# A change to a kernel

A Trainium2 kernel in raw Bass. Each change is traced through the code before it is run; then its result is given, and at the end why.

## The inputs

From the reference program:

~~~python
kernel_name = 'mk_gnn_preln_d2_gnn_r8_5fbe4b'
~~~

The reference program's inputs, by name, type and shape:

~~~text
x: float32 [1250, 512]
src: int32 [40000]
dst: int32 [40000]
edge_attr_512: float32 [40000, 512]
L0_gnn_Wm: float32 [512, 512]
L0_gnn_bm: float32 [512]
L0_gnn_Wu: float32 [512, 1024]
L0_gnn_bu: float32 [512]
L0_gnn_gamma: float32 [512]
L0_gnn_beta: float32 [512]
L1_gnn_W1: float32 [512, 1024]
L1_gnn_b1: float32 [1024]
L1_gnn_W2: float32 [1024, 512]
L1_gnn_b2: float32 [512]
L1_gnn_eps: float32 [1]
~~~

## The kernel

This version passes the check below. Parts that the changes do not touch are left out, as marked.

~~~python
from contextlib import ExitStack
import concourse.bass as bass
from concourse import mybir
F32 = mybir.dt.float32
F32R = mybir.dt.float32r
BF16 = mybir.dt.bfloat16
I32 = mybir.dt.int32
U16 = mybir.dt.uint16
ALU = mybir.AluOpType
ACT = mybir.ActivationFunctionType
AX = mybir.AxisListType
P = 128
SUB = 4
SLOTS = 4
HOTS = 3
SUM_HOTS = 3
TURNS = 2
W = 22
# ... lines 19 to 27 stand in the diff
    HID = W1.shape[1]
    NT = -(-N // P)
    NP = NT * P
    TAIL = N - (NT - 1) * P
    FC = D // P
    KC = HID // P
    GE = SUB * P
    NG = -(-E // GE)
    ETAIL = E - (NG - 1) * GE
    GP = NG + 1
    HB = NT
    KW = HB * W
    AW = NP + W
    SWD = NP + QUAD
    QS = [(0, 512), (512, 512), (1024, 256)]
    NQ = len(QS)
# ... lines 44 to 49 stand in the diff
    H0_AT = list(range(2, 2 + NT))
# ... lines 51 to 62 stand in the diff
    PIECE_AT = FULL + 2
    DEG_AT = PIECE_AT + 6
# ... lines 65 to 68 left out
    assert IN_LOOP <= 2 * NT and HAS_AT + NT <= NG and DEG_AT < OUT_AT
    DEG_BANK = 2
    CHUNK_BANK = [0, 1, 4, 5]
    at = [-(-nc.sbuf_base // 64) * 64]
    def place(name, shape, dt, offset=None):
# ... lines 74 to 79 left out
        return nc.alloc_sbuf_tensor_at(name, shape, dt, offset=offset), offset
    X, x_at = place("X", [P, NT, D], F32)
# ... lines 82 to 84 left out
    A16, a16_at = place("A16", [P, HB, AW], U16)
    aggT, agg_at = place("aggT", [P, FC, SWD], F32)
# ... lines 87 to 90 left out
    WuN, _ = place("WuN", [P, FC, 2 * D], F32, agg_at)
# ... lines 92 to 113 left out
    dst_f, valid, big, hi_f, srel, lo_f, key, tmpf = [place("g_" + name, [P, GE], F32, arc_at + n * GE * 4)[0] for n, name in enumerate(g_names)]
    dst_i, _ = place("dst_i", [P, GE], I32, arc_at + 8 * GE * 4)
    src_i, _ = place("src_i", [P, GE], I32, arc_at + 9 * GE * 4)
# ... lines 117 to 123 left out
    idxT = {n: place("T_" + n, [P, SUB, GP], F32)[0] for n in ("srel", "lo", "hi", "dE")}
# ... lines 125 to 135 left out
    iotaF, _ = place("iotaF", [P, P], F32)
    iotaP, _ = place("iotaP", [P, 256, 2], BF16)
    ident, _ = place("ident", [P, P], F32)
    gammaB, _ = place("gammaB", [P, D], F32)
    buB, bu_at = place("buB", [P, D], F32)
# ... lines 141 to 146 left out
    bmC, _ = place("bmC", [P, FC], F32)
    b1C, _ = place("b1C", [P, KC], F32)
    epsC, epsC_at = place("epsC", [P, 1], F32)
    eps1, _ = place("eps1", [P, 1], F32)
    warm, _ = place("warm", [P, 1], F32, epsC_at)
    m4, _ = place("m4", [P, 4], F32)
    offs, _ = place("offs", [P, 4], U16)
    offrow, _ = place("offrow", [1, NG * 4], U16)
# ... lines 155 to 172 left out
    assert at[0] <= nc.sbuf_usable_end, at[0] - nc.sbuf_usable_end
    ctx = ExitStack()
    with ctx:
        ps = ctx.enter_context(nc.psum_tensor("ps", [P, 8, 512], F32))
        def sem(name):
            return ctx.enter_context(nc.semaphore(name))
# ... lines 179 to 185 stand in the diff
        consts = sem("consts")
        conv = sem("conv")
        counts_done = sem("counts_done")
        deg_mm = sem("deg_mm")
        counts_zero = sem("counts_zero")
        ct_done = sem("ct_done")
# ... lines 192 to 199 left out
        g_ready = sem("g_ready")
        gen_add = sem("gen_add")
# ... lines 202 to 208 stand in the diff
        h1T_mm = sem("h1T_mm")
        h1_ready = sem("h1_ready")
# ... lines 211 to 219 left out
        lo_ready = sem("lo_ready")
        hotK_ready = sem("hotK_ready")
# ... lines 222 to 228 stand in the diff
        low0_ready = sem("low0_ready")
        most_ready = sem("most_ready")
        nb2_ready = sem("nb2_ready")
        nb_ready = sem("nb_ready")
        o_aggr = sem("o_aggr")
# ... lines 234 to 240 stand in the diff
        piece_ready = sem("piece_ready")
        prep = sem("prep")
# ... lines 243 to 248 left out
        small_in = sem("small_in")
# ... lines 250 to 253 left out
        sums_zero = sem("sums_zero")
# ... lines 255 to 263 left out
        ve_ready = sem("ve_ready")
        w1_in = sem("w1_in")
# ... lines 266 to 272 stand in the diff
        x1_ready = sem("x1_ready")
        x1_stats = sem("x1_stats")
        x_in = sem("x_in")
# ... lines 276 to 278 left out
        ea_in = [sem(f"ea_in{s}") for s in range(SLOTS)]
        xt_in = [sem(f"xt_in{i}") for i in range(TB)]
        block = ctx.enter_context(nc.Block())
        edge_g = edge[0:(NG - 1) * GE, :].rearrange("(g h p j) d -> g p h j d", h=2, p=P, j=2)
        edge_tail = edge[(NG - 1) * GE:E, :].rearrange("(p j) d -> p j d", j=2)
        TP = ETAIL // 2
        GEN = NG * (1 + HB)
        @block.sync
        def _(sp):
            sp.wait_ge(pads_set, 2)
            for t, a in ((dst_i, dst), (src_i, src)):
                sp.dma_start(t[0:NG - 1, :], a[0:(NG - 1) * GE].rearrange("(g e) -> g e", e=GE)).then_inc(idx_in, 16)
# ... lines 291 to 304 stand in the diff
                if n < NG - 1:
# ... lines 306 to 316 stand in the diff
                                sp.dma_start(genE[:].rearrange("p (h j) d -> p h j d", h=2),
                                             edge_g[bass.ds(g, 1)].rearrange("g p h j d -> (g p) h j d")).then_inc(gen_ea_in, 16)
# ... lines 319 to 322 left out
            sp.dma_start(betaB[:], beta.rearrange("(a d) -> a d", a=1).broadcast_to([P, D])).then_inc(late_in, 16)
            sp.wait_ge(deg_step, 3 + NT)
            sp.dma_start(b2B[:], b2.rearrange("(a d) -> a d", a=1).broadcast_to([P, D])).then_inc(late_in, 16)
# ... lines 326 to 339 left out
            for b in range(NT):
                rows = P if b < NT - 1 else TAIL
                sp.wait_ge(y_done, b + 1)
                sp.dma_start(out[b * P:b * P + rows, :], U[0:rows, b, :]).then_inc(stored, 16)
            sp.wait_ge(stored, 16 * NT)
        @block.gpsimd
# ... lines 346 to 369 stand in the diff
                pool.wait_ge(hi0_ready, b + 1)
                pool.wait_ge(hT_mm, b + 1)
                nc.gpsimd.tensor_tensor(Hl[:, b, :], X[:, b, :], Hh[:, b, :].bitcast(F32), ALU.subtract).then_inc(low0_ready, 1)
            def add_sums_of(n):
                _, loaded = nc.values_load_multi_w_load_instructions(
                    offrow[0:1, n * 4:n * 4 + 2].bitcast(I32), engines=(mybir.EngineType.Pool,), min_val=0, max_val=(NP << 16) - 1,
                    skip_runtime_bounds_check_because="a pair of least indices of nodes")
                for half, first in enumerate((loaded[0] & 0xFFFF, loaded[0] >> 16)):
                    first = nc.s_assert_within(first, 0, NP - 1, skip_runtime_bounds_check_because="each is the least of indices of nodes")
                    cols = aggT[:, :, bass.ds(first, W)]
                    if half == 0:
                        pool.wait_ge(turned_out, n + 1)
                    if n > 0 or half > 0:
                        pool.wait_ge(early_step, n * 2 + half)
                    sums = turned_sums[n % TURNS][:].rearrange("p (f q) -> p f q", f=FC)[:, :, half * QUAD:half * QUAD + W]
                    nc.gpsimd.tensor_tensor(cols, sums, cols, ALU.add).then_inc(early_step, 1)
            pool.wait_ge(offs_in, 16)
            pool.wait_ge(sums_zero, 1)
# ... lines 388 to 406 left out
            with pool.Fori(0, NT) as b:
                t = U[:, bass.ds(b, 1), :]
                nc.gpsimd.tensor_tensor(t, t, b2B[:].rearrange("p (a d) -> p a d", a=1), ALU.add).then_inc(res_step, 1)
                pool.wait_ge(res_step, b * 3 + 1)
                nc.gpsimd.tensor_tensor(t, t, Hh[:, bass.ds(b, 1), :].bitcast(F32), ALU.add).then_inc(res_step, 1)
                pool.wait_ge(res_step, b * 3 + 2)
# ... lines 413 to 419 stand in the diff
                nc.scalar.copy(Wu1T[:, k, :] if k < FC else Wu2T[:, k - FC, :], ps[:, 6 + n % 2, :]).then_inc(wuT_done, 1)
# ... lines 421 to 432 stand in the diff
                    act.wait_ge(turned, n - TURNS + 1)
                nc.scalar.copy(packed_sums[n % TURNS][:], ps[:, n % 2, 0:D // 2]).then_inc(packed_out, 1)
            def turned_copy(n):
# ... lines 436 to 438 left out
                nc.scalar.copy(turned_sums[n % TURNS][:], ps[:, 2 + n % 2, 0:D // 2]).then_inc(turned_out, 1)
            def h0(b):
                if b == 0:
                    act.wait_ge(nb_ready, 1)
                nc.scalar.activation(X[:, b, :], X[:, b, :], ACT.Relu, bias=nb0[:, b:b + 1], scale=rs0[:, b:b + 1]).then_inc(h0_ready, 1)
            def transposed_h0(b):
                act.wait_ge(hT_mm, b + 1)
                nc.scalar.copy(U[:, b, :], ps[:, ASIDE_BANK["transpose", b], :]).then_inc(hT_done, 1)
# ... lines 447 to 455 stand in the diff
                    act.wait_ge(add_step, 2 * NG)
                if q == 1:
                    act.wait_ge(piece_mm, c + 1)
                if q == 2:
                    act.wait_ge(piece_mm, 2 * NT)
# ... lines 461 to 469 stand in the diff
                if 0 < n <= EARLY:
                    turned_copy(n - 1)
                if n - 1 in ASIDE:
# ... lines 473 to 480 stand in the diff
                    if H0_AT[b] == n:
                        h0(b)
                    if HH_AT[b] == n:
# ... lines 484 to 490 stand in the diff
            for i in range(NG - CONV_AT, len(PIECES)):
                piece_conv(i)
# ... lines 493 to 496 left out
            with act.If(large > COUNT_MAX):
                for c in range(NT):
                    ins = nc.scalar.copy(AR[:, c, :], A16[:, c, 0:NP])
                ins.then_inc(extra_conv, 1)
                act.wait_ge(extra_add, NQ)
            def full_conv(c):
                nc.scalar.copy(AR[:, c, :], A16[:, c, 0:NP]).then_inc(conv, 1)
            def h0_again(b):
# ... lines 505 to 507 left out
                nc.scalar.activation(h0t[b % TB][:], xt[b % TB][:], ACT.Relu, bias=nb0[:, b:b + 1], scale=rs0[:, b:b + 1]).then_inc(h0t_ready, 1)
# ... lines 509 to 511 left out
            def h1(b):
                act.wait_ge(nb2_ready, b + 1)
                act.wait_ge(piece_mm, 2 * NT + b + 1)
                nc.scalar.activation(X[:, b, :], U[:, b, :], ACT.Relu, bias=nb[:, b:b + 1], scale=rs2[:, b:b + 1]).then_inc(h1_ready, 1)
            def h1_high(b):
                act.wait_ge(h1_ready, b + 1)
                nc.scalar.copy(Hh[:, b, :], X[:, b, :]).then_inc(hi1_ready, 1)
            def h1T(b):
                act.wait_ge(h1T_mm, b + 1)
                act.wait_ge(c_mm, b + 1)
                nc.scalar.activation(aggT[:, :, b * P:(b + 1) * P], ps[:, 6 + b % 2, :].rearrange("p (f n) -> p f n", f=FC),
                                     ACT.Copy, scale=eps1[:, 0:1]).then_inc(h1T_done, 1)
# ... lines 524 to 536 left out
            def hidden(start, cols, n):
                for k in range(KC):
                    act.wait_ge(hid_mm, n * KC + k + 1)
                    nc.scalar.activation(hid[:, k, bass.ds(start, cols)], ps[:, CHUNK_BANK[k % 4], 0:cols], ACT.Relu,
                                         bias=b1C[:, k:k + 1]).then_inc(hid_done, 1)
# ... lines 542 to 545 left out
        def _(dve):
            V = nc.vector
            count = [0]
            def step(ins):
                count[0] += 1
                ins.then_inc(prep, 1)
                dve.wait_ge(prep, count[0])
            V.memset(ps[:, 0:2, 0:256], 0.0).then_inc(banks_zero, 1)
            dve.wait_ge(consts, 2)
            V.tensor_scalar(ident[:], iotaF[:], pid[:, 0:1], None, ALU.is_equal).then_inc(ident_ready, 1)
            dve.wait_ge(idx_in, 64)
            G = slice(0, NG)
            def halves(t):
# ... lines 559 to 588 stand in the diff
                n1 = idxT["srel"][:, :, n:n + 1].broadcast_to([P, SUB, W])
                V.tensor_tensor(oneD[n % SUM_HOTS][:], iotaF[:, 0:W].rearrange("p (a n) -> p a n", a=1).broadcast_to([P, SUB, W]), n1,
                                ALU.is_equal).then_inc(hotD_ready, 1)
            def pair_hots(p, hot, width, name, ready):
                if p >= HOTS:
                    dve.wait_ge(counts_done, 2 * (p - HOTS + 1))
                groups = min(2, NG - 2 * p)
                halves_of = 2 * groups
                iota = iotaP[:, 0:width].rearrange("p (a c) j -> p a c j", a=1).broadcast_to([P, halves_of, width, 2])
                mine = pairT[name][:, 2 * p:2 * p + groups].rearrange("p g h (a j) -> p (g h) a j", a=1).broadcast_to([P, halves_of, width, 2])
                V.tensor_tensor(hot[p % HOTS][:, 0:groups].rearrange("p g h c j -> p (g h) c j"), iota, mine, ALU.is_equal).then_inc(ready, 1)
            def key_hots(p):
                pair_hots(p, oneK, KW, "key", hotK_ready)
            def source_hots(p):
                pair_hots(p, oneS, P, "lo", hotS_ready)
# ... lines 604 to 609 left out
            def add_counts(m, half, first):
                cols = A16[:, :, bass.ds(first, W)]
                if half == 0:
                    dve.wait_ge(counts_done, m + 1)
                if m > 0 or half > 0:
                    dve.wait_ge(add_step, m * 2 + half)
                V.tensor_tensor(cols, ps[:, 4 + m % 2, half * KW:(half + 1) * KW].rearrange("p (h w) -> p h w", w=W), cols, ALU.add).then_inc(add_step, 1)
            def turn_blocks(n):
# ... lines 618 to 622 left out
                V.transpose(turned_sums[n % TURNS][:], ps[:, n % 2, 0:D // 2]).then_inc(blocks_turned, 1)
            def add_sums_of(n, half, first):
                cols = aggT[:, :, bass.ds(first, W)]
                if half == 0:
                    dve.wait_ge(blocks_turned, n + 1 - EARLY)
                if n == EARLY and half == 0:
                    dve.wait_ge(early_step, 2 * EARLY)
                else:
                    dve.wait_ge(sum_step, (n - EARLY) * 2 + half)
                sums = turned_sums[n % TURNS][:].rearrange("p (h k w) -> p h k w", h=2, w=QUAD)[:, half, :, 0:W]
                V.tensor_tensor(cols, sums, cols, ALU.add).then_inc(sum_step, 1)
            def bias_out():
# ... lines 635 to 640 stand in the diff
                if c > 1:
                    dve.wait_ge(fold_step, c - 1)
                here = A16[:, c, 0:NP]
# ... lines 644 to 646 left out
                before = A16[:, 0, 0:NP] if c == 1 else acc[:]
                V.tensor_tensor(Dsum[:] if c == HB - 1 else acc[:], before, here, ALU.add).then_inc(fold_step, 1)
            def degrees():
                dve.wait_ge(deg_mm, 1)
                V.tensor_reduce(most1_f[0:1, 0:1], ps[0:1, DEG_BANK, 256:256 + P], AX.X, ALU.max).then_inc(most_ready, 1)
# ... lines 652 to 657 left out
            def has_bias(b):
# ... lines 659 to 662 left out
                V.scalar_tensor_tensor(U[:, b, :], cbB[:], has[:, b:b + 1], U[:, b, :], ALU.mult, ALU.add).then_inc(deg_step, 1)
            def piece_out(q, f):
# ... lines 665 to 675 stand in the diff
            for b in range(NT):
                V.bn_stats(stats[:, b, :], X[:, b, :]).then_inc(ln0, 1)
# ... lines 678 to 681 left out
            V.tensor_scalar(ve[:], mv[:, :, 1], EPS, None, ALU.add).then_inc(ve_ready, 1)
            dve.wait_ge(offs_in, 16)
# ... lines 684 to 691 stand in the diff
                    turn_blocks(n - 1)
# ... lines 693 to 695 left out
                for m in COUNTS[n]:
                    first = count_first
                    add_counts(m, 0, first[0])
                    ahead = m // 2 + HOTS - 1
# ... lines 700 to 715 left out
                if n == 2:
                    dve.wait_ge(rs_ready, 1)
                    V.scalar_tensor_tensor(nb0[:], mv[:, :, 0], -1.0, rs0[:], ALU.mult, ALU.mult).then_inc(nb_ready, 1)
                if n - 1 in ASIDE:
                    kind, k = ASIDE[n - 1]
# ... lines 721 to 727 left out
                if n == FOLD_AT + HB // 2:
                    dve.wait_ge(fold_step, HB - 1)
                    V.tensor_reduce(most[:], Dsum[:], AX.X, ALU.max).then_inc(fold_step, 1)
                if n == DEG_AT:
                    degrees()
                if HAS_AT <= n < HAS_AT + NT:
# ... lines 734 to 743 stand in the diff
                            with dve.Fori(0, NG) as g:
                                dve.wait_ge(gen_mm, b * GEN + g + 1)
                                for j in range(SUB):
                                    last = V.tensor_scalar(genD[:, j, :], iotaF[:], idxT["dE"][:, j, bass.ds(g, 1)], None, ALU.is_equal)
                                last.then_inc(gen_hot, 1)
                                dve.wait_ge(gen_mm, b * GEN + g + 2)
                                V.tensor_tensor(aggT[:, :, bass.ds(b * P, P)], ps[:, 7, :].rearrange("p (f n) -> p f n", f=FC),
                                                aggT[:, :, bass.ds(b * P, P)], ALU.add).then_inc(gen_add, 1)
                                dve.wait_ge(gen_add, b * GEN + g + 1)
                            with dve.Fori(0, HB) as h:
                                V.tensor_scalar(idxT["hit"][:, :, 0:NG], idxT["hi"][:, :, 0:NG], 0.0, None, ALU.is_equal).then_inc(gen_step, 1)
                                with dve.Fori(0, NG) as g:
                                    dve.wait_ge(gen_step, b * (2 * HB + 2) + h * 2 + 1)
                                    dve.wait_ge(gen_mm, b * GEN + NG + h * NG + g + 1)
                                    for j in range(SUB):
                                        V.tensor_scalar(genS[:, j, :], iotaP[:, 0:P, 0], idxT["lo"][:, j, bass.ds(g, 1)], None, ALU.is_equal)
                                        last = V.tensor_scalar(genK[:, j, :], iotaP[:, 0:P, 0], idxT["dE"][:, j, bass.ds(g, 1)],
                                                               idxT["hit"][:, j, bass.ds(g, 1)], ALU.is_equal, ALU.mult)
                                    last.then_inc(gen_hot, 1)
                                    dve.wait_ge(gen_mm, b * GEN + NG + h * NG + g + 2)
                                    V.tensor_tensor(A16[:, bass.ds(h, 1), bass.ds(b * P, P)], ps[:, 7, 0:P].rearrange("p (a d) -> p a d", a=1),
                                                    A16[:, bass.ds(h, 1), bass.ds(b * P, P)], ALU.add).then_inc(gen_add, 1)
                                    dve.wait_ge(gen_add, b * GEN + NG + h * NG + g + 1)
                                V.tensor_scalar(idxT["hi"][:, :, 0:NG], idxT["hi"][:, :, 0:NG], -1.0, None, ALU.add).then_inc(gen_step, 1)
                                dve.wait_ge(gen_step, b * (2 * HB + 2) + h * 2 + 2)
                            V.tensor_scalar(idxT["hi"][:, :, 0:NG], idxT["hi"][:, :, 0:NG], float(HB), None, ALU.add).then_inc(gen_step, 1)
                            V.tensor_scalar(idxT["dE"][:, :, 0:NG], idxT["dE"][:, :, 0:NG], float(-P), None, ALU.add).then_inc(gen_step, 1)
                            dve.wait_ge(gen_step, (b + 1) * (2 * HB + 2))
# ... lines 772 to 781 left out
            def extra(layer):
                done = layer * NQ * NT
                for q, (start, cols) in enumerate(QS):
                    for c in range(NT):
# ... lines 786 to 788 left out
                        V.tensor_tensor(rest[:, 0:cols], A16[:, c, start:start + cols], AR[:, c, start:start + cols].bitcast(F32), ALU.subtract).then_inc(extra_ready, 1)
# ... lines 790 to 838 left out
            def x1_variance(b):
                dve.wait_ge(x1_aggr, b + 1)
                V.tensor_scalar(ve2[:, b:b + 1], mv2[:, b, 1:2], EPS, None, ALU.add).then_inc(ve2_ready, 1)
            def shift(b):
                dve.wait_ge(rs2_ready, b + 1)
                V.scalar_tensor_tensor(nb[:, b:b + 1], mv2[:, b, 0:1], -1.0, rs2[:, b:b + 1], ALU.mult, ALU.mult).then_inc(nb2_ready, 1)
            def low_h1(b):
                dve.wait_ge(hi1_ready, b + 1)
                dve.wait_ge(h1T_mm, b + 1)
                V.tensor_tensor(Hl[:, b, :], X[:, b, :], Hh[:, b, :].bitcast(F32), ALU.subtract).then_inc(split1, 1)
            dve.wait_ge(late_in, 48)
# ... lines 850 to 873 left out
            for b in range(NT):
                dve.wait_ge(y_mm, b + 1)
                dve.wait_ge(res_step, 3 * b + 3)
                rows = P if b < NT - 1 else TAIL
                V.tensor_tensor(U[0:rows, b, :], ps[0:rows, 6 + b % 2, :], U[0:rows, b, :], ALU.add).then_inc(y_done, 1)
        @block.tensor
# ... lines 880 to 918 stand in the diff
                s, h = n % SLOTS, n % SUM_HOTS
                pe.wait_ge(hotD_ready, n + 1)
                pe.wait_ge(ea_in[s], 16 * (n // SLOTS + 1))
                if 2 <= n < EARLY + 2:
                    pe.wait_ge(packed_out, n - 1)
                elif n >= 2:
                    pe.wait_ge(blocks_turned, n - 1 - EARLY)
                if n < EARLY:
                    for j in range(2):
                        for g in range(2):
                            for q in range(2):
                                rows = (q * 2 + g) * QUAD
                                data = ea[s][:, g * 2 + j, :].rearrange("p (c q d) -> p q c d", c=2, q=2)[:, q]
                                to = ps[rows:rows + W, n % 2, 0:256]
                                last = T.matmul(to.rearrange("p (c d) -> p c d", c=2), oneD[h][:, g * 2 + j, :], data,
                                                start=j == 0, stop=j == 1)
                else:
                    for g in range(2):
                        for j in range(2):
                            data = ea[s][:, g * 2 + j, :].rearrange("p (k q e) -> p q k e", k=FC, q=FC)
                            for q in range(FC):
                                to = ps[q * QUAD:q * QUAD + W, n % 2, g * P:(g + 1) * P]
# ... lines 941 to 960 left out
            def degree_products():
                pe.wait_ge(fold_step, HB)
# ... lines 963 to 971 left out
            def u1(b, first):
                pe.wait_ge(hT_done, b + 1)
                for f in range(first, first + 2):
                    last = T.matmul(ps[:, ASIDE_BANK["u1", b], :], U[:, b, f * P:(f + 1) * P], Wu1T[:, f, :], start=f == 0, stop=f == FC - 1)
                if first == 2:
                    last.then_inc(u1_mm, 1)
            def bank_free(what):
                kind, k = what
                if kind == "product" and k < FC:
# ... lines 981 to 988 stand in the diff
                    pe.wait_ge(u1_done, k + 1)
            def aside(kind, k):
                order = ASIDE_ORDER.index((kind, k))
                if order >= 2:
# ... lines 993 to 1002 stand in the diff
                    u1(k, 0)
            def bank(chunk, f, cols):
                if chunk == "A":
                    return ps[:, CHUNK_BANK[f], 0:cols]
                first = {"B": 2, "C": 6, "E": 2, "D": 0}[chunk]
                return ps[:, first + f // 2, (f % 2) * 256:(f % 2) * 256 + cols]
            NODES = {"A": QS[0], "D": QS[2], "E": QS[2], "B": (QS[1][0], 256), "C": (QS[1][0] + 256, 256)}
            def piece(i):
# ... lines 1011 to 1019 left out
                start, cols = QS[q]
                for f in range(FC):
# ... lines 1022 to 1026 left out
                    to = bank("D", f, cols) if q == 2 else ps[:, 4 + f, 0:cols]
# ... lines 1028 to 1031 left out
            for n in range(NG):
# ... lines 1033 to 1039 left out
                if n - 1 in U_AT:
                    u1(U_AT.index(n - 1), 2)
                if n in ASIDE:
                    aside(*ASIDE[n])
                if n == GEN_AT:
                    pe.wait_ge(prep, PREP_ALL)
                    uncovered = pe.value_load(nunc[0:1, 0:1], min_val=0, max_val=2 * E)
# ... lines 1047 to 1052 stand in the diff
                                pe.wait_ge(gen_ea_in, 16 * (b * NG + g) + 16)
                                pe.wait_ge(gen_hot, b * GEN + g + 1)
                                for f in range(FC):
                                    for j in range(SUB):
                                        last = T.matmul(ps[:, 7, f * P:(f + 1) * P], genE[:, j, f * P:(f + 1) * P], genD[:, j, :], start=j == 0, stop=j == SUB - 1)
                                last.then_inc(gen_mm, 1)
                            with pe.Fori(0, HB * NG) as g:
# ... lines 1060 to 1068 left out
            def extra(layer):
                done = layer * NQ * NT
                for q, (start, cols) in enumerate(QS):
                    if q > 0:
                        pe.wait_ge(extra_add, layer * NQ + q)
                    for c in range(NT):
                        pe.wait_ge(extra_ready, done + q * NT + c + 1)
                        for f in range(FC):
                            to, rows = ps[:, CHUNK_BANK[f], 0:cols], slice(f * P, (f + 1) * P)
# ... lines 1078 to 1087 left out
            def times_A(b, chunk):
                pe.wait_ge(split1, b + 1)
                pe.wait_ge(conv, b + 1)
                start, cols = NODES[chunk]
                for f in range(FC):
                    to, rows = bank(chunk, f, cols), slice(f * P, (f + 1) * P)
# ... lines 1094 to 1193 left out
    for i, (shape, dtype) in enumerate(_OUTS):
# ... lines 1195 to 1199 left out
~~~

## The check

Each version is built for the chip and then run in the instruction-level simulator with its race detector on. The run must end, and the outputs must be finite and agree with the reference within bounds. A version can fail by a data race, a semaphore race, a deadlock, NaN or inf, wrong values, a read of memory that it has not written, or a refusal by the build. The simulator fills memory that was never written with NaN and refuses most reads of bytes that still belong to an earlier tile.

## Change 1, to the kernel above

~~~diff
--- before.py
+++ after.py
@@ -19,9 +19,10 @@
 QUAD = 32
 EPS = 1e-5
 COUNT_MAX = 4096
-PREP_OFFS = 9
-PREP_KEYS = 16
-PREP_ALL = 18
+PREP_SPANS = 4
+PREP_KEYS = 11
+PREP_OFFS = 15
+PREP_ALL = 17
 def gnn_kernel(nc, x, src, dst, edge, Wm, bm, Wu, bu, gamma, beta, W1, b1, W2, b2, eps, out):
     N, D = x.shape
     E = edge.shape[0]
@@ -44,6 +45,7 @@
     WU_ORDER = list(range(FC, 2 * FC)) + list(range(FC))
     assert ETAIL % 2 == 0 and ETAIL <= GE // 2 and D == GE and FC == 4 and sum(n for _, n in QS) == NP
     assert len(QS) == 3 and QS[2][1] * 2 == 512 and KW <= 256 and NT == 10
+    EAGER = 2
     COUNTED = [min(NG, (4 * (n + 1) + 2) // 3) for n in range(NG)]
     COUNTS = [list(range(COUNTED[n - 1] if n else 0, COUNTED[n])) for n in range(NG)]
     FULL = COUNTED.index(NG)
@@ -51,12 +53,13 @@
     T_AT = [4, 5, 6, 10, 11, 15, 16, 20, 21, 25]
     U_AT = [7, 12, 17, 22, 27, 32, 37, 42, 47, 52]
     HH_AT = [FULL - 3 + b for b in range(NT)]
-    ASIDE = {0: ("product", FC - 1), 1: ("product", FC), 2: ("indices", 3), 3: ("indices", 4)}
+    ASIDE = {n: ("product", EAGER + n) for n in range(FC + 1 - EAGER)}
     ASIDE |= {T_AT[b]: ("transpose", b) for b in range(NT)} | {U_AT[b]: ("u1", b) for b in range(NT)}
-    ASIDE_ORDER = [("product", k) for k in range(FC - 1)] + [ASIDE[n] for n in sorted(ASIDE)]
+    ASIDE_ORDER = [("product", k) for k in range(EAGER)] + [ASIDE[n] for n in sorted(ASIDE)]
     ASIDE_BANK = {what: 6 + n % 2 for n, what in enumerate(ASIDE_ORDER)}
     GEN_AT = 29
-    assert len(ASIDE) == 4 + 2 * NT and U_AT[-1] + 2 < FULL and GEN_AT not in ASIDE and GEN_AT - 1 not in ASIDE
+    SMALL_AT = 16
+    assert len(ASIDE) == FC + 1 - EAGER + 2 * NT and U_AT[-1] + 2 < FULL and GEN_AT not in ASIDE and GEN_AT - 1 not in ASIDE
     EARLY = FULL + 1
     FOLD_AT = FULL + 1
     CONV_AT = FULL + 1
@@ -179,7 +182,9 @@
         add_step = sem("add_step")
         agg_done = sem("agg_done")
         banks_zero = sem("banks_zero")
+        bm_in = sem("bm_in")
         bmB_done = sem("bmB_done")
+        bu_in = sem("bu_in")
         c_mm = sem("c_mm")
         cb_done = sem("cb_done")
         centered = sem("centered")
@@ -202,7 +207,10 @@
         gen_ea_in = sem("gen_ea_in")
         gen_hot = sem("gen_hot")
         gen_mm = sem("gen_mm")
+        gen_out = sem("gen_out")
+        gen_prep = sem("gen_prep")
         gen_step = sem("gen_step")
+        gen_turned = sem("gen_turned")
         h0_ready = sem("h0_ready")
         h0t_ready = sem("h0t_ready")
         h1T_done = sem("h1T_done")
@@ -222,7 +230,6 @@
         ident_ready = sem("ident_ready")
         idxT_done = sem("idxT_done")
         idxT_mm = sem("idxT_mm")
-        idxT_out = sem("idxT_out")
         idx_in = sem("idx_in")
         late_in = sem("late_in")
         ln0 = sem("ln0")
@@ -234,7 +241,6 @@
         o_stats = sem("o_stats")
         o_sum = sem("o_sum")
         offs_in = sem("offs_in")
-        outside_ready = sem("outside_ready")
         pads_set = sem("pads_set")
         past_large = sem("past_large")
         piece_mm = sem("piece_mm")
@@ -266,7 +272,7 @@
         w2_in = sem("w2_in")
         wm_in = sem("wm_in")
         wu1_in = sem("wu1_in")
-        wu2_in = sem("wu2_in")
+        wu2_in = [sem(f"wu2_in{half}") for half in range(2)]
         wuT_done = sem("wuT_done")
         wuT_mm = sem("wuT_mm")
         x1_aggr = sem("x1_aggr")
@@ -291,14 +297,6 @@
                 sp.dma_start(t[NG - 1:NG, 0:ETAIL], a[(NG - 1) * GE:E].rearrange("(g e) -> g e", g=1)).then_inc(idx_in, 16)
             sp.dma_start(WuN[:, :, 0:D], Wu[:, 0:D].rearrange("(o p) i -> p o i", p=P)).then_inc(wu1_in, 16)
             sp.dma_start(WmN[:], Wm.rearrange("(m p) i -> p m i", p=P)).then_inc(wm_in, 16)
-            sp.wait_ge(pads_set, 3)
-            sp.dma_start(X[:, 0:NT - 1, :], x[0:(NT - 1) * P, :].rearrange("(b p) d -> p b d", p=P)).then_inc(x_in, 16)
-            sp.dma_start(X[0:TAIL, NT - 1, :], x[(NT - 1) * P:N, :]).then_inc(x_in, 16)
-            sp.dma_start(buB[:], bu.rearrange("(a d) -> a d", a=1).broadcast_to([P, D])).then_inc(small_in, 16)
-            sp.dma_start(bmC[:], bm.rearrange("(m p) -> p m", p=P), allow_slow_non_contiguous=True).then_inc(small_in, 16)
-            sp.dma_start(b1C[:], b1.rearrange("(k p) -> p k", p=P), allow_slow_non_contiguous=True).then_inc(small_in, 16)
-            sp.dma_start(epsC[:], eps.rearrange("(a d) -> a d", a=1).broadcast_to([P, 1])).then_inc(small_in, 16)
-            sp.dma_start(gammaB[:], gamma.rearrange("(a d) -> a d", a=1).broadcast_to([P, D])).then_inc(late_in, 16)
             for n in range(NG):
                 if n >= SLOTS:
                     sp.wait_ge(sums_done, n - SLOTS + 1)
@@ -306,11 +304,24 @@
                     sp.dma_start(ea[n % SLOTS][:].rearrange("p (h j) d -> p h j d", h=2), edge_g[n]).then_inc(ea_in[n % SLOTS], 16)
                 else:
                     sp.dma_start(ea[n % SLOTS][0:TP, 0:2, :], edge_tail).then_inc(ea_in[n % SLOTS], 16)
+                if n == 1:
+                    sp.wait_ge(pads_set, 3)
+                    sp.dma_start(X[:, 0:NT - 1, :], x[0:(NT - 1) * P, :].rearrange("(b p) d -> p b d", p=P)).then_inc(x_in, 16)
+                    sp.dma_start(X[0:TAIL, NT - 1, :], x[(NT - 1) * P:N, :]).then_inc(x_in, 16)
+                    sp.dma_start(bmC[:], bm.rearrange("(m p) -> p m", p=P), allow_slow_non_contiguous=True).then_inc(bm_in, 16)
+                if n == SLOTS - 1:
+                    sp.dma_start(buB[:], bu.rearrange("(a d) -> a d", a=1).broadcast_to([P, D])).then_inc(bu_in, 16)
+                if n == SMALL_AT:
+                    sp.dma_start(b1C[:], b1.rearrange("(k p) -> p k", p=P), allow_slow_non_contiguous=True).then_inc(small_in, 16)
+                if n == SMALL_AT + 4:
+                    sp.dma_start(epsC[:], eps.rearrange("(a d) -> a d", a=1).broadcast_to([P, 1])).then_inc(small_in, 16)
+                if n == SMALL_AT + 8:
+                    sp.dma_start(gammaB[:], gamma.rearrange("(a d) -> a d", a=1).broadcast_to([P, D])).then_inc(late_in, 16)
                 if n == GEN_AT + 2:
                     sp.wait_ge(prep, PREP_ALL)
-                    sp.wait_ge(idxT_out, 2)
                     uncovered = sp.value_load(nunc[0:1, 0:1], min_val=0, max_val=2 * E)
                     with sp.If(uncovered > 0):
+                        sp.wait_ge(gen_turned, 2)
                         with sp.Fori(0, NT) as b:
                             with sp.Fori(0, NG - 1) as g:
                                 sp.wait_ge(gen_mm, b * GEN + g + 1)
@@ -346,24 +357,16 @@
         def _(pool):
             nc.gpsimd.memset(dst_i[:], NP - 1).then_inc(pads_set, 1)
             nc.gpsimd.memset(src_i[:], 0).then_inc(pads_set, 1)
-            nc.gpsimd.memset(X[:, NT - 1, :], 0.0).then_inc(pads_set, 1)
             nc.gpsimd.iota(iotaF[:], [[1, P]], base=0, channel_multiplier=0, allow_small_or_imprecise_dtypes=True).then_inc(consts, 1)
             nc.gpsimd.iota(pid[:], [[1, 1]], base=0, channel_multiplier=1, allow_small_or_imprecise_dtypes=True).then_inc(consts, 1)
-            nc.gpsimd.iota(iotaP[:], [[1, 256], [0, 2]], base=0, channel_multiplier=0, allow_small_or_imprecise_dtypes=True).then_inc(consts, 1)
             nc.gpsimd.memset(mhalf[:], -0.5).then_inc(consts, 1)
             nc.gpsimd.memset(onesF[:], 1.0).then_inc(consts, 1)
             nc.gpsimd.memset(offs[:], 0).then_inc(consts, 1)
-            nc.gpsimd.memset(A16[:].bitcast(I32), 0).then_inc(counts_zero, 1)
-            pool.wait_ge(small_in, 64)
+            nc.gpsimd.memset(X[:, NT - 1, :], 0.0).then_inc(pads_set, 1)
+            nc.gpsimd.iota(iotaP[:], [[1, 256], [0, 2]], base=0, channel_multiplier=0, allow_small_or_imprecise_dtypes=True).then_inc(consts, 1)
+            pool.wait_ge(bm_in, 16)
             nc.gpsimd.tensor_copy(bmB[:], bmC[:].rearrange("p (m a) -> p m a", a=1).broadcast_to([P, FC, P])).then_inc(bmB_done, 1)
-            G = slice(0, NG)
-            pool.wait_ge(prep, PREP_KEYS)
-            nc.gpsimd.tensor_scalar(valid[G, :], dst_f[G, :], 1.0, None, ALU.add).then_inc(outside_ready, 1)
-            pool.wait_ge(outside_ready, 1)
-            nc.gpsimd.tensor_tensor(big[G, :], valid[G, :], big[G, :], ALU.mult).then_inc(outside_ready, 1)
-            pool.wait_ge(outside_ready, 2)
-            nc.gpsimd.tensor_scalar(big[G, :], big[G, :], 1.0, None, ALU.subtract).then_inc(outside_ready, 1)
-            pool.wait_ge(consts, 4)
+            pool.wait_ge(consts, 3)
             pool.wait_ge(ve_ready, 1)
             nc.gpsimd.tensor_tensor(rs0[:], ve[:], mhalf[:], ALU.pow).then_inc(rs_ready, 1)
             def low_h0(b):
@@ -413,7 +416,9 @@
                 nc.gpsimd.tensor_tensor(t, t, Hl[:, bass.ds(b, 1), :].bitcast(F32), ALU.add).then_inc(res_step, 1)
         @block.scalar
         def _(act):
-            act.dma_start(WuN[:, :, D:], Wu[:, D:].rearrange("(o p) i -> p o i", p=P)).then_inc(wu2_in, 16)
+            for half in range(2):
+                cols = slice(D + half * D // 2, D + (half + 1) * D // 2)
+                act.dma_start(WuN[:, :, cols], Wu[:, cols].rearrange("(o p) i -> p o i", p=P)).then_inc(wu2_in[half], 16)
             def wuT(n):
                 k = WU_ORDER[n]
                 act.wait_ge(wuT_mm, n + 1)
@@ -421,12 +426,15 @@
             def product_out(k):
                 act.wait_ge(ct_mm, k + 1)
                 nc.scalar.copy(CT[:, k, :], ps[:, ASIDE_BANK["product", k], :]).then_inc(ct_done, 1)
+            def zero_counts(first, last):
+                words = A16[:, first:last, :].bitcast(F32)
+                nc.scalar.activation(words, iotaF[:, 0:1].rearrange("p (a b) -> p a b", a=1).broadcast_to(list(words.shape)), ACT.Copy,
+                                     scale=0.0).then_inc(counts_zero, 1)
+            act.wait_ge(consts, 1)
+            zero_counts(0, HB // 2)
             for n in range(2 * FC):
                 wuT(n)
-            act.wait_ge(consts, 1)
-            nc.scalar.activation(aggT[:], iotaF[:, 0:1].rearrange("p (a b) -> p a b", a=1).broadcast_to([P, FC, SWD]), ACT.Copy, scale=0.0).then_inc(sums_zero, 1)
-            act.wait_ge(prep, PREP_OFFS)
-            act.dma_start(offrow[:].rearrange("a (g k) -> a g k", k=4), offs[0:NG, :]).then_inc(offs_in, 16)
+            zero_counts(HB // 2, HB)
             def packed_copy(n):
                 act.wait_ge(sums_done, n + 1)
                 if n >= TURNS:
@@ -447,9 +455,6 @@
             def high_h0(b):
                 act.wait_ge(h0_ready, b + 1)
                 nc.scalar.copy(Hh[:, b, :], X[:, b, :]).then_inc(hi0_ready, 1)
-            def indices_out(q, name):
-                act.wait_ge(idxT_mm, q + 1)
-                nc.scalar.copy(idxT[name][:, :, 0:NG], ps[:, ASIDE_BANK["indices", q], 0:SUB * GP].rearrange("p (j g) -> p j g", j=SUB)[:, :, 0:NG]).then_inc(idxT_out, 1)
             def piece_conv(i):
                 q, c = PIECES[i]
                 if i == 0:
@@ -461,9 +466,11 @@
                 start, cols = QS[q]
                 nc.scalar.copy((ARd if q == 2 else ARc)[:, c, :], A16[:, c, start:start + cols]).then_inc(piece_ready, 1)
             product_out(0)
-            act.wait_ge(consts, 5)
-            product_out(1)
-            product_out(2)
+            act.wait_ge(prep, PREP_OFFS)
+            act.dma_start(offrow[:].rearrange("a (g k) -> a g k", k=4), offs[0:NG, :]).then_inc(offs_in, 16)
+            nc.scalar.activation(aggT[:], iotaF[:, 0:1].rearrange("p (a b) -> p a b", a=1).broadcast_to([P, FC, SWD]), ACT.Copy, scale=0.0).then_inc(sums_zero, 1)
+            for k in range(1, EAGER):
+                product_out(k)
             for n in range(NG):
                 if n < EARLY:
                     packed_copy(n)
@@ -473,8 +480,6 @@
                     kind, k = ASIDE[n - 1]
                     if kind == "product" and k < FC:
                         product_out(k)
-                    elif kind == "indices":
-                        indices_out(k, ("hi", "dE")[k - 3])
                     elif kind == "transpose":
                         transposed_h0(k)
                 for b in range(NT):
@@ -484,7 +489,7 @@
                         high_h0(b)
                 if CONV_AT <= n < CONV_AT + 2 * NT:
                     piece_conv(n - CONV_AT)
-            act.wait_ge(small_in, 64)
+            act.wait_ge(small_in, 32)
             nc.scalar.activation(eps1[:], epsC[:], ACT.Copy, bias=1.0).then_inc(eps_ready, 1)
             act.wait_ge(eps_ready, 1)
             nc.scalar.activation(warm[:], onesF[:], ACT.Gelu).then_inc(eps_ready, 1)
@@ -559,30 +564,31 @@
                 return t[G, :].rearrange("g (h p) -> g h p", h=2)
             step(V.tensor_copy(dst_f[G, :], dst_i[G, :]))
             step(V.tensor_reduce(m4[G, 0:2], halves(dst_f), AX.X, ALU.min))
-            dve.wait_ge(consts, 6)
+            step(V.tensor_tensor(halves(srel), halves(dst_f), m4[G, 0:2].rearrange("g (h a) -> g h a", a=1).broadcast_to([NG, 2, GE // 2]), ALU.subtract))
+            step(V.tensor_scalar(hi_f[G, :].bitcast(I32), src_i[G, :], 7, None, ALU.logical_shift_right))
+            assert count[0] == PREP_SPANS
+            step(V.tensor_scalar(src_i[G, :], src_i[G, :], P - 1, None, ALU.bitwise_and))
+            step(V.tensor_copy(hi_f[G, :], hi_f[G, :].bitcast(I32)))
+            step(V.scalar_tensor_tensor(key[G, :], hi_f[G, :], float(W), srel[G, :], ALU.mult, ALU.add))
+            step(V.tensor_scalar(tmpf[G, :], srel[G, :], float(W), 4096.0, ALU.is_ge, ALU.mult))
+            step(V.tensor_tensor(key[G, :], key[G, :], tmpf[G, :], ALU.add))
+            step(V.tensor_copy(lo_f[G, :], src_i[G, :]))
+            dve.wait_ge(consts, 5)
             step(V.tensor_copy(offs[G, 0:2], m4[G, 0:2]))
-            step(V.tensor_tensor(halves(srel), halves(dst_f), m4[G, 0:2].rearrange("g (h a) -> g h a", a=1).broadcast_to([NG, 2, GE // 2]), ALU.subtract))
+            assert count[0] == PREP_KEYS
             step(V.tensor_scalar(valid[G, :], dst_f[G, :], float(N), None, ALU.is_lt))
             step(V.scalar_tensor_tensor(big[G, :], srel[G, :], float(W), valid[G, :], ALU.is_ge, ALU.mult))
             step(V.tensor_reduce(m4[G, 2:3], big[G, :], AX.X, ALU.add))
             step(V.tensor_copy(offs[G, 2:3], m4[G, 2:3]))
-            step(V.tensor_scalar(hi_f[G, :].bitcast(I32), src_i[G, :], 7, None, ALU.logical_shift_right))
             assert count[0] == PREP_OFFS
-            step(V.tensor_scalar(src_i[G, :], src_i[G, :], P - 1, None, ALU.bitwise_and))
-            step(V.tensor_copy(hi_f[G, :], hi_f[G, :].bitcast(I32)))
-            step(V.tensor_copy(lo_f[G, :], src_i[G, :]))
-            step(V.scalar_tensor_tensor(key[G, :], hi_f[G, :], float(W), srel[G, :], ALU.mult, ALU.add))
-            step(V.tensor_scalar(tmpf[G, :], srel[G, :], float(W), 4096.0, ALU.is_ge, ALU.mult))
-            step(V.tensor_tensor(key[G, :], key[G, :], tmpf[G, :], ALU.add))
-            step(V.memset(idxT["hit"][:], 0.0))
-            assert count[0] == PREP_KEYS
-            for q, name in enumerate(("srel", "key", "lo")):
+            def index_table(q, name):
                 dve.wait_ge(idxT_mm, q + 1)
                 turned_table = ps[:, 2 + q, 0:SUB * GP].rearrange("p (j g) -> p j g", j=SUB)[:, :, 0:NG]
                 if name == "srel":
                     V.tensor_copy(idxT[name][:, :, 0:NG], turned_table).then_inc(idxT_done, 1)
                 else:
                     V.tensor_copy(pairT[name][:, 0:NG].rearrange("p g h j -> p (h j) g"), turned_table).then_inc(idxT_done, 1)
+                dve.wait_ge(idxT_done, q + 1)
             def sums_hots(n):
                 if n >= SUM_HOTS:
                     dve.wait_ge(sums_done, n - SUM_HOTS + 1)
@@ -635,6 +641,8 @@
                 dve.wait_ge(ct_mm, FC + 1)
                 V.tensor_copy(cbB[:], ps[:, ASIDE_BANK["product", FC], :]).then_inc(cb_done, 1)
             def u1(b):
+                if b == 0:
+                    dve.wait_ge(bu_in, 16)
                 dve.wait_ge(u1_mm, b + 1)
                 V.tensor_tensor(U[:, b, :], ps[:, ASIDE_BANK["u1", b], :], buB[:], ALU.add).then_inc(u1_done, 1)
             def fold(c):
@@ -665,11 +673,15 @@
                 start, cols = QS[q]
                 part = aggT[:, f, start:start + cols]
                 V.tensor_tensor(part, ps[:, 4 + f, 0:cols], part, ALU.add).then_inc(agg_done, 1)
-            dve.wait_ge(idxT_done, 3)
-            dve.wait_ge(consts, 3)
+            index_table(0, "srel")
             for n in range(SUM_HOTS):
                 sums_hots(n)
-            for p in range(HOTS - 1):
+            dve.wait_ge(consts, 6)
+            index_table(1, "key")
+            key_hots(0)
+            index_table(2, "lo")
+            source_hots(0)
+            for p in range(1, HOTS - 1):
                 key_hots(p)
                 source_hots(p)
             dve.wait_ge(x_in, 32)
@@ -684,8 +696,7 @@
             step(V.tensor_reduce(nunc_f[0:1, 0:1], offrow[:].rearrange("a (g k) -> a k g", k=4)[:, 2, :], AX.X, ALU.add))
             step(V.tensor_copy(nunc[0:1, 0:1], nunc_f[0:1, 0:1]))
             assert count[0] == PREP_ALL
-            dve.wait_ge(counts_zero, 1)
-            dve.wait_ge(small_in, 64)
+            dve.wait_ge(counts_zero, 2)
             count_first, sum_first = offsets(0), None
             for n in range(NG):
                 if n > EARLY:
@@ -734,10 +745,20 @@
                     has_bias(n - HAS_AT)
                 if n == GEN_AT:
                     dve.wait_ge(add_step, COUNTED[n] * 2)
-                    dve.wait_ge(idxT_out, 2)
                     uncovered = dve.value_load(nunc[0:1, 0:1], min_val=0, max_val=2 * E)
                     with dve.If(uncovered > 0):
                         dve.wait_ge(early_step, n * 2)
+                        V.tensor_scalar(valid[G, :], dst_f[G, :], 1.0, None, ALU.add).then_inc(gen_prep, 1)
+                        V.memset(idxT["hit"][:], 0.0).then_inc(gen_out, 1)
+                        dve.wait_ge(gen_prep, 1)
+                        V.tensor_tensor(big[G, :], valid[G, :], big[G, :], ALU.mult).then_inc(gen_prep, 1)
+                        dve.wait_ge(gen_prep, 2)
+                        V.tensor_scalar(big[G, :], big[G, :], 1.0, None, ALU.subtract).then_inc(gen_prep, 1)
+                        for q, name in enumerate(("hi", "dE")):
+                            dve.wait_ge(gen_turned, q + 1)
+                            turned_table = ps[:, 6 + q, 0:SUB * GP].rearrange("p (j g) -> p j g", j=SUB)[:, :, 0:NG]
+                            V.tensor_copy(idxT[name][:, :, 0:NG], turned_table).then_inc(gen_out, 1)
+                        dve.wait_ge(gen_out, 3)
                         V.tensor_copy(idxT["lo"][:, :, 0:NG], pairT["lo"][:, 0:NG].rearrange("p g h j -> p (h j) g")).then_inc(lo_ready, 1)
                         dve.wait_ge(lo_ready, 1)
                         with dve.Fori(0, NT) as b:
@@ -880,39 +901,40 @@
         def _(pe):
             T = nc.tensor
             pe.wait_ge(ident_ready, 1)
-            pe.wait_ge(wu2_in, 16)
             def transpose_wu(n):
                 k = WU_ORDER[n]
                 for o in range(FC):
                     last = T.transpose(ps[:, 6 + n % 2, o * P:(o + 1) * P], WuN[:, o, k * P:(k + 1) * P], ident[:])
                 last.then_inc(wuT_mm, 1)
             for n in range(2 * FC):
+                if n == 0 or n == FC // 2:
+                    pe.wait_ge(wu2_in[n // (FC // 2)], 16)
                 if n == FC:
                     pe.wait_ge(wu1_in, 16)
                 if n >= 2:
                     pe.wait_ge(wuT_done, n - 1)
                 transpose_wu(n)
-            pe.wait_ge(wuT_done, 2 * FC)
             def product(k):
+                if k < 2:
+                    pe.wait_ge(wuT_done, 2 * FC - 1 + k)
                 if k == FC:
                     pe.wait_ge(bmB_done, 1)
                 for m in range(FC):
                     last = T.matmul(ps[:, ASIDE_BANK["product", k], :], WmN[:, m, k * P:(k + 1) * P] if k < FC else bmB[:, m, :], Wu2T[:, m, :],
                                     start=m == 0, stop=m == FC - 1)
                 last.then_inc(ct_mm, 1)
-            def transpose_indices(mine, to):
+            def transpose_indices(mine, to, ready):
                 for j in range(SUB):
                     cols = slice((j // 2) * (GE // 2) + j % 2, (j // 2 + 1) * (GE // 2), 2)
                     last = T.transpose(ps[:, to, j * GP:j * GP + NG], mine[0:NG, cols], ident[0:NG, 0:NG])
-                last.then_inc(idxT_mm, 1)
+                last.then_inc(ready, 1)
             pe.wait_ge(wm_in, 16)
             product(0)
             pe.wait_ge(prep, PREP_KEYS)
             for q, mine in enumerate((srel, key, lo_f)):
-                transpose_indices(mine, 2 + q)
-            product(1)
-            pe.wait_ge(ct_done, 1)
-            product(2)
+                transpose_indices(mine, 2 + q, idxT_mm)
+            for k in range(1, EAGER):
+                product(k)
             pe.wait_ge(idxT_done, 3)
             pe.wait_ge(banks_zero, 1)
             def sums(n):
@@ -981,8 +1003,6 @@
                     pe.wait_ge(ct_done, k + 1)
                 elif kind == "product":
                     pe.wait_ge(cb_done, 1)
-                elif kind == "indices":
-                    pe.wait_ge(idxT_out, k - 2)
                 elif kind == "transpose":
                     pe.wait_ge(hT_done, k + 1)
                 else:
@@ -993,10 +1013,6 @@
                     bank_free(ASIDE_ORDER[order - 2])
                 if kind == "product":
                     product(k)
-                elif kind == "indices":
-                    if k == 4:
-                        pe.wait_ge(outside_ready, 3)
-                    transpose_indices((hi_f, big)[k - 3], ASIDE_BANK[kind, k])
                 elif kind == "transpose":
                     transpose_h0(k)
                 else:
@@ -1047,6 +1063,10 @@
                     with pe.If(uncovered > 0):
                         for what in ASIDE_ORDER[:ASIDE_ORDER.index(ASIDE[max(k for k in ASIDE if k < GEN_AT)]) + 1][-2:]:
                             bank_free(what)
+                        pe.wait_ge(gen_prep, 3)
+                        for q, mine in enumerate((hi_f, big)):
+                            transpose_indices(mine, 6 + q, gen_turned)
+                        pe.wait_ge(gen_out, 3)
                         T.sem_inc(gen_mm, 1)
                         with pe.Fori(0, NT) as b:
                             with pe.Fori(0, NG) as g:
~~~

### Trace

1. Hunks in order.
- Constants: PREP_SPANS 4, PREP_KEYS 11, PREP_OFFS 15, PREP_ALL 17; `EAGER = 2`, `SMALL_AT = 16`; ASIDE loses "indices" and gains ("product", 2) at trip 0; banks 6 and 7 are reassigned.
- Semaphores: bm_in, bu_in, gen_out, gen_prep, gen_turned and two wu2_in are added; idxT_out, outside_ready and the single wu2_in go.
- SP: X, bmC, buB, b1C, epsC and gammaB loads move into the edge loop; the gen branch waits `gen_turned`.
- Pool: consts are reordered; the A16 memset and the outside arithmetic go.
- Act: Wu is loaded in two halves; `zero_counts` clears A16; the offrow DMA and the aggT clear move.
- DVE: prep is reordered, index tables become calls, hi/dE are built inside the gen branch.
- PE: finer waits in the prologue, with gen transposes into banks 6 and 7.

2. Prep counts. Steps: dst_f 1, m4 2, srel 3, hi_f shift 4 (SPANS). Then src_i mask 5, hi_f copy 6, key 7, tmpf 8, key 9, lo_f 10, offs[0:2] 11 (KEYS). Then valid 12, big 13, m4 14, offs[2:3] 15 (OFFS), nunc_f 16, nunc 17 (ALL). All asserts hold. The shift reads src_i before the mask overwrites it, and each step waits for its predecessor. PE transposes srel, key and lo_f after 11, when they are final.

3. Pool constants. The order is iotaF 1, pid 2, mhalf 3, onesF 4, offs 5, iotaP 6. DVE writes offs after `consts, 5`; Pool uses mhalf after 3; DVE waits 6 before `key_hots(0)`, the first iotaP reader. Does the removal of Act's `consts, 5` expose onesF? Act waits `prep, PREP_OFFS`, and step 11 already lies behind DVE's `consts, 5`. The order is inherited. PE's wait for prep 11 covers it in the same way.

4. Wu halves. `D + half * D // 2` gives columns 512–767 and 768–1023. WU_ORDER starts k = 4, 5, 6, 7; n = 0, 1 read 512–767 after wu2_in[0], and n = 2, 3 read 768–1023 after wu2_in[1]. n = 4 waits wu1_in. Each half has its own semaphore, so the Trainium skill's warning on shared DMA semaphores does not bite.

5. Products and banks. ASIDE_ORDER is product 0..4, T0, T1, T2, u1 0, and so on; banks are 6, 7, 6, 7, 6, 7 in turn. Can product(0) overwrite an unread transpose in bank 6? The last user is n = 6, and the wait is `wuT_done` 7. product(1) in bank 7 waits 8. The Wu2T rows come from n = 0..3, so they are ready.
Trip 0: product 2 waits ct_done 1. Trip 1: product 3 waits ct_done 2. Trip 2: product 4 waits ct_done 3 and bmB_done. T0 at trip 4 waits ct_done 4; T1 at 5 waits cb_done. The length assert is 3 + 20 = 23. Act emits products 2 and 3 at n = 1 and 2, and `bias_out` falls at DVE n = 3. The DVE dispatch is left out, but ASIDE already held a product below FC there.

6. A16 clear. AW = 1280 + 22 = 1302 U16, so a row is 2604 bytes, or 651 words; the second half begins at 13020 bytes, divisible by 4. The input is iotaF column 0, written by consts 1, and 0 × 0.0 is +0.0, all zero bits. Shape [P, 5, 651] matches the broadcast. Two increments meet `counts_zero, 2` before the first `add_counts`. Both halves precede any conversion, which Act issues behind `add_step`.

7. aggT clear over WuN. They share agg_at. Act has passed wuT(7), which waits `wuT_mm` 8, so every PE read of WuN is complete before the clear. Pool waits `sums_zero, 1`.

8. Cycle in the prologue? PE does product(0) before waiting prep 11; DVE reaches prep 15 with idx_in and consts only. Act waits ct_mm 1, then prep 15, then sends offrow; DVE waits offs_in only after its hots. PE's index transposes need prep 11, and product(1) needs wuT_done 8, given before Act blocks. DVE waits idxT_mm 1, 2, 3 in the order in which PE signals, then gives idxT_done 3. No cycle closes.

9. Index tables. Banks 2, 3 and 4 are read by DVE, and PE waits `idxT_done, 3` before sums. The new `dve.wait_ge(idxT_done, q + 1)` orders the srel reads by `sums_hots` and the key/lo reads by the pair hots, as the Trainium skill requires for a same-engine read after write.

10. Loads. SP at n = 1 waits pads_set 3, which Pool reaches before `bm_in`. Loads at n = 0..3 need no sums. DVE's x_in and Pool's bmC are therefore served before the loop. buB is read in `u1(0)` after bu_in. small_in is now b1C and epsC: the total of 32 equals Act's wait, ahead of `eps1` and `hidden`. late_in is still gammaB, betaB and b2B, 48. NG exceeds 55 by the U_AT assert, so trips 16, 20 and 24 exist.

11. Gen branch at 29. DVE rewrites valid and big, waiting gen_prep 1 and 2 between; the third gives 3. PE waits the last two asides (T9, u1 4) free, then gen_prep 3, then transposes hi_f to bank 6 and big to bank 7. DVE waits gen_turned 1 and 2, copies hi and dE, and with the memset of hit reaches gen_out 3. PE waits that before `T.sem_inc(gen_mm, 1)`, so the gen matmuls in bank 7 cannot meet the copy.
SP's first genE write needs gen_mm 1, hence gen_out 3, so an alias of genE with big or hi_f would be safe. idx, big and dE formulas match the removed ones.

12. Do dst_f, hi_f and big survive to trip 29? They sit at arc_at; other tenants are in left-out lines. The name points to the converted A pieces; `piece_conv` starts at FULL + 1, above 55, and its visible wait `add_step, 2 * NG` comes after DVE leaves the gen branch. No printed write hits them between; the remaining placements cannot be settled.

13. Weighing: the counts, banks and waits all close. The riskiest new access is the late read of hi_f and big with transposes into banks 6 and 7; `pe.wait_ge(gen_prep, 3)` and `pe.wait_ge(gen_out, 3)` close the data and bank sides. The A16 clear is closed by `counts_zero, 2`. The remaining doubt is unseen aliasing and unseen waits. The version is forecast to pass.

Verdict before the run: it passes the check (chance of passing: 86 in 100).

### Result

The version passed the check. It also gave the right result on a Trainium2 chip.

## Why change 1 passed

A near version failed with a semaphore race:

~~~text
SemaphoreRace: PE (I-5710) waits for semaphore $193 wu2_in >= 16, which can be met by Activation (I-1723) (incremented it to 16) and also by Activation (I-1724) (incremented it to 32): on hardware the wait may pass after either.
~~~

From that version to this one:

~~~diff
--- before.py
+++ after.py
@@ -273,5 +273,5 @@
         wm_in = sem("wm_in")
         wu1_in = sem("wu1_in")
-        wu2_in = sem("wu2_in")
+        wu2_in = [sem(f"wu2_in{half}") for half in range(2)]
         wuT_done = sem("wuT_done")
         wuT_mm = sem("wuT_mm")
@@ -419,5 +419,5 @@
             for half in range(2):
                 cols = slice(D + half * D // 2, D + (half + 1) * D // 2)
-                act.dma_start(WuN[:, :, cols], Wu[:, cols].rearrange("(o p) i -> p o i", p=P)).then_inc(wu2_in, 16)
+                act.dma_start(WuN[:, :, cols], Wu[:, cols].rearrange("(o p) i -> p o i", p=P)).then_inc(wu2_in[half], 16)
             def wuT(n):
                 k = WU_ORDER[n]
@@ -909,5 +909,5 @@
             for n in range(2 * FC):
                 if n == 0 or n == FC // 2:
-                    pe.wait_ge(wu2_in, 16 * (n // (FC // 2) + 1))
+                    pe.wait_ge(wu2_in[n // (FC // 2)], 16)
                 if n == FC:
                     pe.wait_ge(wu1_in, 16)
~~~

The near version broke at the split Wu load. `act.dma_start(WuN[:, :, cols], ...)` now runs twice with no wait between the two copies. PE wants columns 512 to 767 first (k = 4, 5) and 768 to 1023 later (k = 6, 7).

The near version counted both copies on one `wu2_in` and waited `16 * (n // (FC // 2) + 1)`, that is 16 at n = 0 and 32 at n = 2. Its message names PE I-5710 waiting `wu2_in >= 16`, which I-1723 or I-1724 can meet. These are likely the first and the second half; the wait is the one at n = 0, since the other asks for 32.

The Trainium skill's DMA page gives the rule: a copy's 16 is made up by engines that finish independently, so two copies in flight on one semaphore can fill 16 together before the first has landed. `transpose_wu(0)` could then read columns still arriving.

The passing lines are `.then_inc(wu2_in[half], 16)` and `pe.wait_ge(wu2_in[n // (FC // 2)], 16)`. Each count of 16 has one producer. The wait of 32 at n = 2 was sound, because it needs both copies in full. The other new waits also close by their counts: `counts_zero, 2`, `gen_prep, 3`, `gen_out, 3`. The pass on the chip is reported; no chip run of the near version is given.

The trace in hindsight. Step 4 decided it: "Each half has its own semaphore", with the shared-semaphore warning named, which is exactly the near version's fault. Step 13 instead ranked the gen branch at trip 29 as riskiest; the run gives no sign of a fault there, and whether the data take that branch is not printed.

In step 1, "banks 6 and 7 are reassigned" is too strong: two entries leave `ASIDE_ORDER`, so every aside that stays keeps its bank (T0 has bank 7 before and after). The recount holds: prep 11, 15 and 17; rows of 2604 bytes; `small_in` 32; ASIDE length 23; T9 and u1 4 as the last asides before trip 29.

Step 12 rested on left-out placements near `arc_at`, and step 5 on a left-out DVE dispatch. The pass settles the dispatch for this build; it settles the aliasing only for the paths actually run.

To carry over. When one DMA load is split into two copies with no wait between them and a consumer waits for the first alone, check that each copy has its own semaphore; a shared count of 16 does not say which copy has landed.
